# A change to a kernel

A Trainium2 kernel in Tile. Each change is traced through the code before it is run; then its result is given, and at the end why.

## The kernel

This version passes the check below. Parts that the changes do not touch are left out, as marked.

~~~python
import struct
from contextlib import ExitStack
import concourse.bass as bass
import concourse.tile as tile
from concourse import mybir
from concourse.bass import ds
from concourse.masks import make_identity
from concourse._compat import with_exitstack
F32 = mybir.dt.float32
BF16 = mybir.dt.bfloat16
I32 = mybir.dt.int32
U16 = mybir.dt.uint16
# ... lines 13 to 20 left out
P = 128
# ... lines 22 to 25 left out
def common_path(
# ... lines 27 to 35 left out
    b1: bass.AP,
# ... lines 37 to 42 left out
):
    nc = tc.nc
    N, C = x.shape
    E = src.shape[0]
    HC = W.shape[1]
    D = a.shape[0] // 2
    H = HC // D
    HID = W1.shape[1]
    NX = Wg.shape[1]
    KC = C // P
    KH = HID // P
    EPS = 1e-5
    SLOPE = 0.2
    NB = -(-N // P)
# ... lines 57 to 60 left out
    ND, NC, WIN = 14, 4, 40
    NR = WIN - ND
    NS = NC * P
    T = ND + NC
    HT = T // 3
    TW = HC + 2 * H
    FB = 4
    NPH = -(-NB // FB)
    G = P // 4
    RW = C + 4
# ... lines 71 to 75 left out
    const = ctx.enter_context(tc.tile_pool(name="const", bufs=1))
    dram = ctx.enter_context(tc.tile_pool(name="scratch", bufs=1, space=DRAM))
    dram4 = ctx.enter_context(tc.tile_pool(name="scratch4", bufs=4, space=DRAM))
    table = dram.tile([N, TW], F32, name="table")
    keys = dram.tile([NWIN, WIN], I32, name="keys")
# ... lines 81 to 93 left out
    before = const.tile([P, P], F32, name="before")
    nc.vector.tensor_scalar(before, iota_r, iota_p, None, op0=ALU.is_gt)
    ones = const.tile([P, P], F32, name="ones")
    nc.vector.memset(ones, 1.0)
    token = const.tile([P, NB], F32, name="token")
    nc.gpsimd.iota(token, pattern=[[P, NB]], base=0, channel_multiplier=1,
# ... lines 100 to 102 left out
    bd3 = const.tile([3, NX * C], BF16, name="bd3")
# ... lines 104 to 106 left out
    first_f = const.tile([P, NB + 1], F32, name="first_f")
    nc.gpsimd.iota(first_f[:, 0:1], pattern=[[0, 1]], base=0, channel_multiplier=KS,
                   allow_small_or_imprecise_dtypes=True)
    first = const.tile([P, NB + 1], I32, name="first")
    nc.gpsimd.iota(first[:, 0:1], pattern=[[0, 1]], base=0, channel_multiplier=KS)
    cnt = const.tile([P, NB], F32, name="cnt")
    late = const.tile([P, NB, 2], F32, name="late")
    bad = const.tile([P, 3], F32, name="bad")
    src_term = const.tile([P, NB, 2 * H, 3], BF16, name="src_term")
    def rows_of(b):
        return min(P, N - b * P)
    def rsqrt(pool, o, var, name):
        n = list(var.shape)
        ve = pool.tile(n, F32, name=name + "ve")
        nc.vector.tensor_scalar(ve, var, EPS, None, op0=ALU.add)
        gi = pool.tile(n, I32, name=name + "gi")
        nc.vector.tensor_single_scalar(gi, ve.bitcast(I32), 1, op=ALU.logical_shift_right)
        nc.vector.tensor_scalar(gi, gi, -1.0, float(0x5F375A00), op0=ALU.mult, op1=ALU.add)
        g = gi.bitcast(F32)
        sq = pool.tile(n, F32, name=name + "sq")
        for it in range(3):
            nc.vector.tensor_mul(sq, g, g)
            nc.vector.scalar_tensor_tensor(sq, sq, -0.5, ve, op0=ALU.mult, op1=ALU.mult)
            nc.vector.scalar_tensor_tensor(o if it == 2 else g, sq, 1.5, g, op0=ALU.add, op1=ALU.mult)
    def thirds(o, v, pool, name):
        piece = pool.tile([3, v.shape[-1]], BF16, name=name, bufs=1)
        for i in range(3):
            nc.vector.tensor_copy(piece, v)
            if i == 0:
                nc.vector.tensor_scalar(o, piece, ident[:3, 0:1], None, op0=ALU.mult)
            else:
                nc.vector.scalar_tensor_tensor(o, piece, ident[:3, i:i + 1], o, op0=ALU.mult, op1=ALU.add)
            if i < 2:
                nc.vector.tensor_sub(v, v, piece)
    with ExitStack() as edges:
        edges.enter_context(tc.manual_schedule())
        plan = []
        def at(slot, place, fn, *args):
            plan.append((slot, place, len(plan), fn, args))
        kp = edges.enter_context(tc.tile_pool(name="keyp", bufs=2))
        gp = edges.enter_context(tc.tile_pool(name="gath", bufs=6))
        ep = edges.enter_context(tc.tile_pool(name="edge", bufs=2))
        fc = edges.enter_context(tc.tile_pool(name="ffnc", bufs=1))
        fw = edges.enter_context(tc.tile_pool(name="ffnw", bufs=2))
        pfix = edges.enter_context(tc.tile_pool(name="pfix", bufs=1, space=PSUM))
        ps2 = edges.enter_context(tc.tile_pool(name="eps2", bufs=2, space=PSUM))
        pff = edges.enter_context(tc.tile_pool(name="pff", bufs=3, space=PSUM))
        fix = pfix.tile([P, 512], F32, name="fix")
        iota_ps = fix[:, :P]
        nc.vector.tensor_copy(iota_ps, iota_r)
# ... lines 157 to 166 stand in the diff
            nc.sync.dma_start(out=t[:, :E0], in_=v[:E0 * P].rearrange("(p c) -> p c", c=E0))
            return t
        src_i = load_edges("src_i", src, 0x1FFF)
        dst_i = load_edges("dst_i", dst, 0)
        if E > E0 * P:
            with nc.allow_non_contiguous_dma(reason="under 128 edges"):
                for t, v in ((src_i, src), (dst_i, dst)):
                    nc.sync.dma_start(out=t[:E - E0 * P, E0:E0 + 1],
                                      in_=v[E0 * P:].rearrange("(p c) -> p c", c=1))
        w_sb = sp.tile([P, KC, TW], F32, name="w_sb")
        nc.scalar.dma_start(out=w_sb[:, :, :HC], in_=W.rearrange("(k p) c -> p k c", p=P))
        a_bc = sp.tile([P, 2 * D], F32, name="a_bc")
        nc.scalar.dma_start(out=a_bc, in_=a.partition_broadcast(P))
        bias = sp.tile([P, TW], F32, name="bias")
        nc.scalar.dma_start(out=bias[:, :HC], in_=Wb.partition_broadcast(P))
        key0 = src_i
        keya = sp.tile([P, ES], F32, name="keya")
        keyb = sp.tile([P, ES], F32, name="keyb")
        flat = keys.rearrange("n w -> (n w)")
        filler = sp.tile([P, KS - ES], I32, name="filler")
        nc.gpsimd.memset(filler, 0x43FFE000)
        junk1 = sp.tile([P, H], F32, name="junk1")
# ... lines 189 to 192 left out
        def exchange(v, o, d, flip):
# ... lines 194 to 196 left out
            if n:
# ... lines 198 to 200 left out
                pairs.append((a4[:, :, 0, :], hi[0], b4[:, :, 0, :], hi[1]))
            r = ES - n
            if r > d:
# ... lines 204 to 207 left out
                pairs.append((v[:, lo0:lo1], hi[0], o[:, lo0:lo1], hi[1]))
# ... lines 209 to 214 left out
            for c0, c1 in stays:
                if c1 > c0:
                    nc.vector.tensor_copy(o[:, c0:c1], v[:, c0:c1])
        steps = []
        half = 1
        while half < ES:
            d, flip = half, True
            while d:
                steps.append((d, flip))
                d, flip = d // 2, False
            half *= 2
        bufs = [key0.bitcast(F32)] + [keyb if i % 2 == 0 else keya for i in range(len(steps))]
# ... lines 227 to 229 left out
        def keep_keys():
            nc.sync.dma_start(out=by_row[:, :ES], in_=bufs[-1].bitcast(I32))
        bias3 = sp.tile([3, TW], BF16, name="bias3")
        sq = sp.tile([P, KC, H], F32, name="sq")
        top = sp.tile([P, H], F32, name="top")
        junk2 = sp.tile([P, D], F32, name="junk2")
        def columns(k):
            v = bias if k == KC else w_sb[:, k, :]
            for h in range(H):
                for j, av in ((HC + h, a_bc[:, D:]), (HC + H + h, a_bc[:, :D])):
                    nc.vector.scalar_tensor_tensor(junk2, v[:, h * D:(h + 1) * D], 1.0, av,
                                                   op0=ALU.mult, op1=ALU.mult, accum_out=v[:, j:j + 1])
        def bound():
            nc.vector.tensor_mul(sq, w_sb[:, :, HC:HC + H], w_sb[:, :, HC:HC + H])
            p_sq = ps2.tile([P, 512], F32, name="pm")
            for k in range(KC):
                nc.tensor.matmul(p_sq[:, :H], ones, sq[:, k, :], start=(k == 0), stop=(k == KC - 1))
            nc.scalar.activation(top, p_sq[:, :H], AF.Sqrt, scale=1.001 * C)
        def bias_rows():
            nc.vector.tensor_add(bias[:, HC + H:], bias[:, HC + H:], bias[:, HC:HC + H])
            nc.vector.tensor_add(bias[:, HC + H:], bias[:, HC + H:], top)
            nc.vector.tensor_scalar(bias[:, HC:HC + H], top, -1.0, None, op0=ALU.mult)
# ... lines 252 to 304 stand in the diff
            for k in range(KC):
                nc.tensor.transpose(pT[:, k * P:(k + 1) * P], xn[:, k * P:(k + 1) * P], ident)
        def n_turned(b):
            xT = node["xT", b] = wp.tile([P, KC * P], F32, name="xT")
            nc.scalar.copy(xT, node.pop(("pT", b))[:, :KC * P])
        def n_project(b):
            pW = node["pW", b] = pff.tile([P, 512], F32, name="pf")
            xT = node.pop(("xT", b))
            nc.tensor.matmul(pW[:, :TW], ones_bf[:3, :], bias3, start=True, stop=False)
            for k in range(KC):
# ... lines 315 to 336 stand in the diff
            nc.vector.tensor_scalar(fac[:, :, 0, :], z_all, 1.0 - SLOPE, 0.0, op0=ALU.mult, op1=ALU.min)
            nc.vector.tensor_scalar(fac[:, :, 1, :], z_all, SLOPE - 1.0, 0.0, op0=ALU.mult, op1=ALU.min)
            nc.scalar.activation(facf, facf, AF.Exp)
        def node_terms():
            for i in range(3):
                nc.vector.tensor_copy(src_term[:, :, :, i], facf)
                if i < 2:
                    nc.vector.tensor_sub(facf, facf, src_term[:, :, :, i])
        for k in range(KC):
            early(0.1, columns, k)
        early(0.2, bound)
        early(0.3, columns, KC)
# ... lines 349 to 381 stand in the diff
            pre.close()
            wts = edges.enter_context(tc.tile_pool(name="wts", bufs=1))
            wt["w1"] = wts.tile([P, KC, HID], F32, name="w1_sb")
            nc.sync.dma_start(out=wt["w1"], in_=W1.rearrange("(k p) f -> p k f", p=P))
            wt["b1"] = wts.tile([P, KH], F32, name="b1_sb")
            wt["wg"] = wts.tile([P, KH, G], F32, name="wg_sb")
            nc.vector.memset(wt["wg"], 0.0)
            with nc.allow_non_contiguous_dma(reason="small loads"):
                nc.sync.dma_start(out=wt["b1"], in_=b1.rearrange("(j p) -> p j", p=P))
                nc.sync.dma_start(out=wt["wg"][:, :, :NX], in_=Wg.rearrange("(j p) e -> p j e", p=P))
            wt["bg"] = wts.tile([P, NX], F32, name="bg_bc")
            nc.sync.dma_start(out=wt["bg"], in_=bg.partition_broadcast(P))
            wt["wd"] = wts.tile([P, NX * KH * C], F32, name="wd_sb")
# ... lines 395 to 398 left out
        def expert_weights(e):
            wdv = wt["wd"].rearrange("p (e j c) -> p e j c", e=NX, c=C)
            nc.sync.dma_start(out=wdv[:, e], in_=Wd[e].rearrange("(j p) c -> p j c", p=P))
        def expert_bias():
            v = fw.tile([P, KH, 2 * P], F32, name="hT").rearrange("p j t -> p (j t)")[:3, :NX * C]
# ... lines 404 to 411 left out
        win, kept, rows, own, sums, res = {}, {}, {}, {}, {}, {}
        def window(b):
            win[b] = kp.tile([P, WIN], I32, name="win")
            seen["latest"] = "win"
            nc.gpsimd.indirect_dma_start(
                out=win[b], out_offset=None, in_=keys[:, :],
                in_offset=bass.IndirectOffsetOnAxis(ap=first[:, b:b + 1], axis=1))
        def measure(b):
            w = win[b].bitcast(F32)
            mine = kp.tile([P, WIN], F32, name="mine")
            mark = int(0x40000000 + ((b + 1) << 20))
            nc.vector.tensor_scalar(mine, w, of_bits(mark), None, op0=ALU.is_lt, op1=ALU.add,
                                    accum_out=cnt[:, b:b + 1])
            nc.vector.tensor_add(first_f[:, b + 1:b + 2], first_f[:, b:b + 1], cnt[:, b:b + 1])
# ... lines 426 to 432 stand in the diff
            nc.tensor.matmul(p_o[:, 1:2], ones, kept[b]["over"], start=True, stop=True)
        def split(b):
            w = win.pop(b)
            over, p_o = kept[b]["over"], kept[b]["po"]
            nc.vector.tensor_copy(late[:, b, :], p_o)
            base = late[:, b, 0:1]
            stop = kp.tile([P, 1], F32, name="stop")
            nc.vector.tensor_add(stop, base, over)
            rest_i = kp.tile([P, NR], I32, name="rest_i")
            nc.vector.tensor_single_scalar(rest_i, w[:, ND:], 0xFFFFF, op=ALU.bitwise_and)
            rest = kp.tile([P, NR + 1], F32, name="rest")
            nc.vector.tensor_scalar(rest[:, :NR], rest_i, 8192.0, None, op0=ALU.add)
            nc.vector.tensor_copy(rest[:, NR:], base)
            pick = kp.tile([P, NS], F32, name="pick")
            nc.vector.tensor_scalar(pick, iota_s, base, None, op0=ALU.is_ge)
            nc.vector.scalar_tensor_tensor(pick, iota_s, stop, pick, op0=ALU.is_lt, op1=ALU.mult)
            top_i = kp.tile([P, ND], I32, name="top_i")
# ... lines 450 to 458 stand in the diff
            nc.vector.tensor_scalar(cnt, late[:, :, 1], float(NS), None, op0=ALU.is_gt, op1=ALU.max,
                                    accum_out=bad[:, 1:2])
            p_bad = fix[:1, 488:491]
            nc.tensor.matmul(p_bad, ones[:, :1], bad, start=True, stop=True)
            odd_f = fc.tile([1, 1], F32, name="odd_f")
            nc.vector.tensor_reduce(odd_f, p_bad, AX.X, ALU.max)
            nc.vector.tensor_scalar(odd, odd_f, 0.0, None, op0=ALU.is_gt)
        def gather_late(b):
            k = kept[b]
            k["pm"] = ps2.tile([P, 512], F32, name="pm")
            pk = k["pm"][:, :NC * (NR + 1)].rearrange("p (c r) -> p c r", c=NC)
            for c in range(NC):
                nc.tensor.matmul(pk[:, c, :], k["pick"][:, c * P:(c + 1) * P], k["rest"], start=True, stop=True)
        def choose(b):
            k = kept[b]
            loc, dsti = k["loc"], k["dsti"]
            pk = k["pm"][:, :NC * (NR + 1)].rearrange("p (c r) -> p c r", c=NC)
            col = kp.tile([P, NC], F32, name="col")
            nc.vector.tensor_sub(col, slot_of, pk[:, :, NR])
            hit = kp.tile([P, NC, NR], F32, name="hit")
# ... lines 479 to 481 left out
            got = kp.tile([P, NC], F32, name="got")
            nc.vector.tensor_reduce(got, hit, AX.X, ALU.add)
            got_i = kp.tile([P, NC], I32, name="got_i")
            nc.vector.tensor_copy(got_i, got)
            nc.vector.tensor_single_scalar(dsti[:, ND:], got_i, 0x1FFF, op=ALU.bitwise_and)
            nc.vector.tensor_single_scalar(got_i, got_i, 13, op=ALU.logical_shift_right)
            nc.vector.tensor_scalar(loc[:, ND:], got_i, -1.0, None, op0=ALU.add)
        def spread(b):
            k = kept[b]
            pl = k.pop("pm")[:T, 512 - P:]
            nc.tensor.transpose(pl, k["loc"], ident)
            lT = kp.tile([T, P], BF16, name="lT")
            nc.scalar.copy(lT, pl)
            lrow = dram4.tile([T, P], BF16, name="lrow")
            nc.sync.dma_start(out=lrow, in_=lT)
            k["lbc"] = kp.tile([P, T * P], BF16, name="lbc")
            nc.sync.dma_start(out=k["lbc"], in_=lrow.rearrange("t p -> (t p)").partition_broadcast(P))
        def compare(b):
            lbc = kept[b]["lbc"]
            nc.vector.tensor_scalar(lbc, lbc, iota_p, None, op0=ALU.is_equal)
        def factors(b):
            k = kept[b]
            k["ps"] = ps2.tile([P, 512], F32, name="pm")
            p_s = k["ps"][:, :T * 2 * H * 3].rearrange("p (t c) -> p t c", t=T)
            lbc = k.pop("lbc")
            for t in range(T):
                nc.tensor.matmul(p_s[:, t], lbc[:, t * P:(t + 1) * P],
                                 src_term[:, b].rearrange("p a i -> p (a i)"), start=True, stop=True)
        def factor_sums(b):
            k = kept[b]
            k["fs"] = ep.tile([P, T, 2 * H], F32, name="fs")
            p_s = k.pop("ps")[:, :T * 2 * H * 3].rearrange("p (t a i) -> p t a i", t=T, i=3)
            nc.vector.tensor_reduce(k["fs"], p_s, AX.X, ALU.add)
        def fetch(b, q):
            wg = gp.tile([P, HT, TW], F32, name="wg")
            seen["latest"] = "wg"
            for t in range(HT):
                nc.gpsimd.indirect_dma_start(
                    out=wg[:, t, :], out_offset=None, in_=table[:, :],
                    in_offset=bass.IndirectOffsetOnAxis(ap=kept[b]["dsti"][:, q * HT + t:q * HT + t + 1], axis=0))
            rows[b, q] = [wg]
        def owned(b):
            r = rows_of(b)
            own[b] = ep.tile([P, 2, C], F32, name="own")
            nc.sync.dma_start(out=own[b][:r, 0, :], in_=x[b * P:b * P + r, :])
            nc.sync.dma_start(out=own[b][:r, 1, :], in_=table[b * P:b * P + r, :HC])
        def compare_back(b, q):
            hot = ep.tile([P, HT, P], F32, name="hot", bufs=3)
            nc.vector.tensor_tensor(hot, iota_ps.unsqueeze(1).to_broadcast([P, HT, P]),
                                    kept[b]["loc"][:, q * HT:(q + 1) * HT].unsqueeze(2).to_broadcast([P, HT, P]),
                                    op=ALU.is_equal)
            rows[b, q].append(hot)
        def weigh(b, q):
            wg = rows[b, q][0]
            ts = slice(q * HT, (q + 1) * HT)
            w0 = P + (b % 2) * T * H
            p_w = fix[:, w0:w0 + T * H].rearrange("p (t h) -> p t h", h=H)[:, ts, :]
            fe = ep.tile([P, HT, 2 * H], F32, name="fe")
            nc.vector.tensor_mul(fe, kept[b]["fs"][:, ts, :], wg[:, :, HC:])
            nc.vector.tensor_max(p_w, fe[:, :, :H], fe[:, :, H:])
            nc.scalar.copy(wg[:, :, HC:HC + H], p_w)
            wgv = wg[:, :, :HC].rearrange("p t (h d) -> p t h d", d=D)
            nc.vector.tensor_mul(wgv, wgv, p_w.unsqueeze(3).to_broadcast([P, HT, H, D]))
        def add_up(b, q):
            wg, hot = rows.pop((b, q))
            if q == 0:
                sums[b] = ps2.tile([P, HC + H], F32, name="p_a")
            for t in range(HT):
                nc.tensor.matmul(sums[b], hot[:, t, :], wg[:, t, :HC + H],
                                 start=(q == 0 and t == 0), stop=(q * HT + t == T - 1))
        def finish(b):
            kept.pop(b)
            r = rows_of(b)
# ... lines 555 to 562 left out
            xo, wo = own[b][:r, 0, :], own.pop(b)[:r, 1, :]
            p_a = sums.pop(b)
            lone = ep.tile([P, 1], F32, name="lone")
            nc.vector.tensor_scalar(lone[:r], p_a[:r, HC:HC + 1], 0.0, None, op0=ALU.is_equal)
            den = ep.tile([P, H], F32, name="den")
            nc.vector.tensor_scalar(den[:r], p_a[:r, HC:], lone[:r], None, op0=ALU.add)
            nc.vector.reciprocal(den[:r], den[:r])
            nc.vector.scalar_tensor_tensor(xo, wo, lone[:r], xo, op0=ALU.mult, op1=ALU.add)
            for h in range(H):
                hs = slice(h * D, (h + 1) * D)
                nc.vector.scalar_tensor_tensor(o[:, hs], p_a[:r, hs], den[:r, h:h + 1], xo[:, hs],
                                               op0=ALU.mult, op1=ALU.add)
            st = ep.tile([P, 6], F32, name="st2")
            nc.vector.bn_stats(st[:r], o[:, :C])
            nc.vector.bn_aggr(res[k]["mom"][:r, i, :], st[:r])
# ... lines 578 to 586 left out
        nc.vector.tensor_scalar(done, heads[:1], 1.0 / P, None, op0=ALU.mult)
        seen = {}
        idle = fc.tile([1, 1], F32, name="idle")
        def distinct(ins, group):
            if group in seen:
                tc.declare_no_dep(ins, group=group, reason="places are distinct")
            tc.add_to_no_dep_group(group, ins)
            seen[group] = 1
        def apart(group):
            if seen.get("latest") == group:
                nc.gpsimd.memset(idle, 0.0)
            seen["latest"] = group
        def normed(v, name):
            xn = fw.tile([P, C], F32, name=name)
            nc.scalar.activation(xn, v[:, :C], AF.Identity, bias=v[:, C:C + 1], scale=v[:, C + 1:C + 2])
# ... lines 602 to 680 left out
        def g_choose(k):
            bs = blocks_of(k)
            nb = len(bs)
            lg, mx = res[k].pop("lg")[:, :nb], res[k].pop("mx")[:, :nb]
            mxb = mx.unsqueeze(2).to_broadcast([P, nb, NX])
            sx = fw.tile([P, FB], F32, name="sx")[:, :nb]
            nc.vector.tensor_reduce(sx, lg, AX.X, ALU.add)
# ... lines 688 to 690 left out
            nc.vector.tensor_copy(res[k]["rows"][:, :nb, C + 2], mx)
# ... lines 692 to 696 left out
            r = rows_of(bs[-1])
            if r < P:
                nc.vector.memset(oh, 0.0)
            for b0, b1, rr in ((0, nb - 1, P), (nb - 1, nb, r)) if r < P else ((0, nb, P),):
                if b1 > b0:
                    nc.vector.tensor_tensor(oh[:rr, b0:b1], ordb[:rr, b0:b1], mxb[:rr, b0:b1], op=ALU.is_equal)
# ... lines 703 to 708 left out
        def g_place(k):
            nb = len(blocks_of(k))
            oh, pr = res[k].pop("oh"), res[k].pop("pr")
            p_bef = pr[:, :nb * NX].rearrange("p (b e) -> p b e", e=NX)
            p_tot = pr[:, 64:64 + nb * NX].rearrange("p (b e) -> p b e", e=NX)
            at = fw.tile([P, FB + 1, NX], F32, name="at")
# ... lines 715 to 721 left out
            nc.vector.tensor_reduce(place[:, :nb], at[:, :nb], AX.X, ALU.add)
            place_i = res[k]["place"] = fw.tile([P, FB], I32, name="place_i")
            nc.vector.tensor_copy(place_i[:, :nb], place[:, :nb])
        def g_send(k):
            place_i, rr = res[k].pop("place"), res[k].pop("rows")
            for i, b in enumerate(blocks_of(k)):
                r = rows_of(b)
                apart("rows")
                st = nc.gpsimd.indirect_dma_start(
                    out=by_expert[:, :], out_offset=bass.IndirectOffsetOnAxis(ap=place_i[:r, i:i + 1], axis=0),
                    in_=rr[:r, i, :], in_offset=None)
                distinct(st.ins, "rows")
        def pad_lists():
            end_i = fw.tile([1, NX], I32, name="end_i")
            nc.vector.tensor_copy(end_i, count[:1])
            for e in range(NX):
                _, eo = nc.values_load_multi_w_load_instructions(
                    end_i[:, e:e + 1], engines=[SP], min_val=0, max_val=SPARE - P,
                    skip_runtime_bounds_check_because="a list holds N rows at most")
                st = nc.sync.dma_start(out=by_expert[ds(eo[0], P), :], in_=blank)
                distinct(st.ins, "rows")
        def tabulate(k, n, last):
            if last:
                pad_lists()
            full_i = fw.tile([1, NX], I32, name="full_i")
            nc.vector.tensor_scalar(full_i, count[:1], float(P - 1 if last else 0), None, op0=ALU.add)
# ... lines 748 to 753 left out
            nc.vector.tensor_tensor_scan(upto[:, 1:], avail, avail, 0.0, op0=ALU.add, op1=ALU.max)
# ... lines 755 to 762 left out
            nc.vector.tensor_reduce(tab_f[:, 0, :], past[:, :, 1:], AX.X, ALU.add)
# ... lines 764 to 766 left out
            nc.vector.tensor_reduce(tab_f[:, 1, :], pickd, AX.X, ALU.add)
            nc.vector.tensor_add(tab_f[:, 1, :], tab_f[:, 1, :], iota_s[:1, :n])
            if last:
                spare = fw.tile([1, NMAX], F32, name="spare")[:, :n]
                nc.vector.tensor_scalar(spare, tab_f[:, 1, :], -1.0, float(SPARE // P), op0=ALU.mult, op1=ALU.add)
# ... lines 772 to 774 left out
            who = res[k]["who"] = fw.tile([1, NMAX, 2], I32, name="who")
            nc.vector.tensor_scalar(who[:, :n, 0], tab_f[:, 0, :], float(KH * C), None, op0=ALU.mult)
            nc.vector.tensor_scalar(who[:, :n, 1], tab_f[:, 0, :], float(C), None, op0=ALU.mult)
            where = res[k]["where"] = fw.tile([1, NMAX], I32, name="where")
            nc.vector.tensor_scalar(where[:, :n], tab_f[:, 1, :], float(P), None, op0=ALU.mult)
        def w_load(k, t0, nt):
            _, ro = nc.values_load_multi_w_load_instructions(
# ... lines 782 to 789 left out
        def w_turn(k, t0, nt):
            res[k]["wpT", t0] = turn(res[k].pop(("wxn", t0)))
        def w_turned(k, t0, nt):
            res[k]["wxT", t0] = turned(res[k].pop(("wpT", t0)), nt)
        def w_hidden(k, t0, nt, part):
            if part == 0:
                res[k]["whT", t0] = fw.tile([P, KH, 2 * P], F32, name="hT")
            xT = res[k]["wxT", t0] if part == 0 else res[k].pop(("wxT", t0))
            hidden(xT, res[k]["whT", t0], nt, range(part * KH // 2, (part + 1) * KH // 2))
        def w_expert(k, t0, i):
# ... lines 800 to 802 left out
            _, wo = nc.values_load_multi_w_load_instructions(
                who[0:1, t0 + i, 0:1], engines=[PE], min_val=0, max_val=(NX - 1) * KH * C,
                skip_runtime_bounds_check_because=reason)
            _, bo = nc.values_load_multi_w_load_instructions(
                who[0:1, t0 + i, 1:2], engines=[PE], min_val=0, max_val=(NX - 1) * C,
                skip_runtime_bounds_check_because=reason)
            py = res[k]["py", t0, i] = pff.tile([P, 512], F32, name="pf")
            nc.tensor.matmul(py[:, :C], ones_bf[:3, :], bd3[:, ds(bo[0], C)], start=True, stop=False)
            for j in range(KH):
                nc.tensor.matmul(py[:, :C], hT[:, j, i * P:(i + 1) * P],
                                 wt["wd"][:, ds(wo[0] + j * C, C)], start=False, stop=(j == KH - 1))
        def w_out(k, t0, i):
            sr = res[k]["sr", t0]
            if i == 0:
                idx = res[k]["idx", t0] = fw.tile([P, 2], I32, name="idx", bufs=4)
                nc.vector.tensor_copy(idx, sr[:, :, C + 3])
            y = res[k]["y", t0, i] = fw.tile([P, C], F32, name="y", bufs=3)
            nc.vector.scalar_tensor_tensor(y, res[k].pop(("py", t0, i))[:, :C], sr[:, i, C + 2:C + 3], sr[:, i, :C],
                                           op0=ALU.mult, op1=ALU.add)
        def w_send(k, t0, i):
            apart("out")
            st = nc.gpsimd.indirect_dma_start(
                out=out[:, :], out_offset=bass.IndirectOffsetOnAxis(ap=res[k]["idx", t0][:, i:i + 1], axis=0),
                in_=res[k].pop(("y", t0, i)), in_offset=None, bounds_check=N - 1, oob_is_err=False)
# ... lines 827 to 840 stand in the diff
            for q in range(3):
                at(u + q, 30, fetch, b, q)
                at(u + q + 1, 48, compare_back, b, q)
                at(u + q + 1, 50, weigh, b, q)
                at(u + q + 2, 32, add_up, b, q)
            at(u + 5, 14, finish, b)
        at(3 * NB + 1, 90, judge)
        worked = 0
        for k in range(NPH):
            bs = blocks_of(k)
            u = 3 * bs[-1] + 5
            last = k == NPH - 1
# ... lines 853 to 898 left out
        for _, _, _, fn, args in sorted(plan):
            fn(*args)
@with_exitstack
def gat_then_ffn_kernel(
# ... lines 903 to 911 left out
    b1: bass.AP,
# ... lines 913 to 917 left out
):
    keep = ctx.enter_context(tc.tile_pool(name="keep", bufs=1))
    odd = keep.tile([1, 1], I32, name="odd")
    common_path(tc, x, src, dst, W, Wb, a, W1, b1, Wg, bg, Wd, bd, out, odd)
    flag = tc.nc.values_load(odd[0:1, 0:1], min_val=0, max_val=1,
                             skip_runtime_bounds_check_because="a flag, 0 or 1")
    with tc.If(flag > 0):
        general_path(tc, x, src, dst, W, Wb, a, W1, b1, Wg, bg, Wd, bd, out)
@with_exitstack
def general_path(
# ... lines 928 to 936 left out
    b1: bass.AP,
# ... lines 938 to 942 left out
):
    nc = tc.nc
    N, C = x.shape
    E = src.shape[0]
    HC = W.shape[1]
    D = a.shape[0] // 2
    H = HC // D
    HID = W1.shape[1]
    NX = Wg.shape[1]
    KC = C // P
    KH = HID // P
    EPS = 1e-5
    SLOPE = 0.2
    NB = -(-N // P)
    NBP = NB + 1
    EC = -(-E // P)
    G = 4
    NT = -(-((EC * P + NBP * (P - 1)) // P) // G) * G
    DA = D + 1
    TW = H * DA + H
# ... lines 963 to 966 left out
    const = ctx.enter_context(tc.tile_pool(name="g_const", bufs=1))
    dram = ctx.enter_context(tc.tile_pool(name="g_scratch", bufs=1, space=DRAM))
    table = dram.tile([N, TW], F32, name="table")
    slots = dram.tile([P * NT, 2], I32, name="slots")
# ... lines 971 to 979 left out
    nc.vector.memset(eps_t, EPS)
# ... lines 981 to 987 left out
    loc = const.tile([P, NT], F32, name="loc")
# ... lines 989 to 992 left out
    def rows_of(b):
        return min(P, N - b * P)
    def norm_of(pool, stats_in, rows, name):
        st = pool.tile([P, len(stats_in), 6], F32, name=name + "st")
        for i, v in enumerate(stats_in):
            nc.vector.bn_stats(st[:rows, i, :], v)
        mv = pool.tile([P, 2], F32, name=name + "mv")
        nc.vector.bn_aggr(mv[:rows], st[:rows].rearrange("p a s -> p (a s)"))
        rs = pool.tile([P, 1], F32, name=name + "rs")
# ... lines 1002 to 1004 left out
    with ExitStack() as sort:
        sp = sort.enter_context(tc.tile_pool(name="g_sort", bufs=1))
# ... lines 1007 to 1030 left out
        before = sp.tile([P, P], F32, name="before")
        nc.vector.tensor_scalar(before, iota_r, iota_p, None, op0=ALU.is_gt)
# ... lines 1033 to 1037 left out
        for k in range(NBLK):
            c0, c1 = cuts[k], cuts[k + 1]
# ... lines 1040 to 1057 left out
        nc.tensor.matmul(p_pre, before, row, start=True, stop=True)
# ... lines 1059 to 1087 left out
        for k in range(NBLK):
            c0, c1 = cuts[k], cuts[k + 1]
# ... lines 1090 to 1103 left out
            for c in range(c0, c1):
                st = nc.gpsimd.indirect_dma_start(
# ... lines 1106 to 1112 left out
        wp = sort.enter_context(tc.tile_pool(name="g_projw", bufs=3))
        pps = sort.enter_context(tc.tile_pool(name="g_projps", bufs=2, space=PSUM))
# ... lines 1115 to 1120 left out
        for b in range(NB):
# ... lines 1122 to 1124 left out
            mv, rs = norm_of(wp, [xt[:r]], r, "n1")
            xn = wp.tile([P, C], F32, name="xn")
# ... lines 1127 to 1132 left out
            pW = pps.tile([P, HC], F32, name="pW")
            for k in range(KC):
                nc.tensor.matmul(pW[:r], xT[:, k, :r], w_sb[:, k, :], start=(k == 0), stop=(k == KC - 1))
            tb = wp.tile([P, TW], F32, name="tb")
# ... lines 1137 to 1140 left out
            junk = wp.tile([P, D], F32, name="junk")
            for h in range(H):
                nc.vector.scalar_tensor_tensor(junk[:r], tbv[:r, h, :D], 1.0, a_bc[:r, :D],
                                               op0=ALU.mult, op1=ALU.mult,
                                               accum_out=statev[:r, b, H + h:H + h + 1])
                nc.vector.scalar_tensor_tensor(junk[:r], tbv[:r, h, :D], 1.0, a_bc[:r, D:],
                                               op0=ALU.mult, op1=ALU.mult,
                                               accum_out=tb[:r, H * DA + h:H * DA + h + 1])
# ... lines 1149 to 1152 left out
    wts = ctx.enter_context(tc.tile_pool(name="g_wts", bufs=1))
# ... lines 1154 to 1167 left out
    with ExitStack() as edges:
        gp = edges.enter_context(tc.tile_pool(name="g_gath", bufs=3))
        ep = edges.enter_context(tc.tile_pool(name="g_edge", bufs=2))
# ... lines 1171 to 1174 left out
        def scores(t0):
# ... lines 1176 to 1195 left out
            _, blk_of = nc.values_load_multi_w_load_instructions(
# ... lines 1197 to 1251 left out
    with ExitStack() as fin:
        fp = fin.enter_context(tc.tile_pool(name="g_fin", bufs=4))
        for b in range(NB):
# ... lines 1255 to 1270 left out
            mv, rs = norm_of(fp, [av[:, h, :D] for h in range(H)], r, "n2")
            nc.vector.tensor_copy(norm2[:r, b, 0:1], mv[:r, 0:1])
            nc.vector.tensor_copy(norm2[:r, b, 1:2], rs[:r])
    with ExitStack() as ffn:
        fc = ffn.enter_context(tc.tile_pool(name="g_ffnc", bufs=1))
        fw = ffn.enter_context(tc.tile_pool(name="g_ffnw", bufs=2))
        fo = ffn.enter_context(tc.tile_pool(name="g_ffno", bufs=3))
# ... lines 1278 to 1282 left out
        for b0 in range(0, NB, 4):
# ... lines 1284 to 1288 left out
            for b, r in zip(bs, rows):
                xn = fo.tile([P, C], F32, name="xn2", bufs=6)
# ... lines 1291 to 1348 left out
                    py = q2.tile([P, 2, C], F32, name="py")
# ... lines 1350 to 1359 left out
def kernel(**inputs):
# ... lines 1361 to 1367 left out
    for name in _INS:
        a = _np.ascontiguousarray(inputs[name])
        arrays[f"in_{name}_dram"] = a
        args.append(nc.dram_tensor(f"in_{name}_dram", a.shape, _mybir.dt.from_np(a.dtype), kind="ExternalInput").ap())
    for i, (shape, dtype) in enumerate(_OUTS):
        dt = _mybir.dt.from_np(_np.dtype(dtype))
        args.append(nc.dram_tensor(f"out_{i}_dram", shape, dt, kind="ExternalOutput").ap())
# ... lines 1375 to 1379 left out
~~~

## The check

Each version is built for the chip and then run in the instruction-level simulator with its race detector on. The run must end, and the outputs must be finite and agree with the reference within bounds. A version can fail by a data race, a semaphore race, a deadlock, NaN or inf, wrong values, a read of memory that it has not written, or a refusal by the build. The simulator fills memory that was never written with NaN and refuses most reads of bytes that still belong to an earlier tile. Tile gives a tile its slot at its first write; tiles of one tag take their slots in the order in which the code first writes them, while other ready work may be reordered; a deadlock over slots is found when the kernel is built.

## Change 1, to the kernel above

~~~diff
--- before.py
+++ after.py
@@ -157,10 +157,10 @@
         pre = ExitStack()
         sp = pre.enter_context(tc.tile_pool(name="sort", bufs=1))
         wp = pre.enter_context(tc.tile_pool(name="projw", bufs=3))
-        gpool = pre.enter_context(tc.tile_pool(name="projg", bufs=4))
+        gpool = pre.enter_context(tc.tile_pool(name="projg", bufs=3))
         def early(t, fn, *args):
             at((t - TG) / TS, 0, fn, *args)
-        TG, TS = 106.0, 2.0
+        TG, TS = 104.0, 2.0
         def load_edges(name, v, fill):
             t = sp.tile([P, ES], I32, name=name)
             nc.gpsimd.memset(t[:, E0:], fill)
@@ -252,53 +252,58 @@
             nc.vector.tensor_scalar(junk1, top, SPREAD / 2, None, op0=ALU.is_gt, op1=ALU.max,
                                     accum_out=bad[:, 2:3])
             thirds(bias3, bias[:3], sp, "bias_p")
-        sizes = [8, 8, 8, 8, 8, 5]
-        sizes.append(NB - sum(sizes))
-        GB = max(sizes)
-        heads_of = [sum(sizes[:g]) for g in range(len(sizes))]
-        group = [(b0, n) for b0, n in zip(heads_of, sizes) for _ in range(n)]
+        CH, ACT_ST = 4, 16
         z_all = sp.tile([P, NB, H], F32, name="z_all")
+        mv = sp.tile([P, NB, 2], F32, name="mv")
+        rs = sp.tile([P, NB], F32, name="rs")
+        nm = sp.tile([P, NB], F32, name="nm")
         node = {}
-        def load_x(b0):
-            nb = group[b0][1]
-            xg = node["xg", b0] = gpool.tile([P, GB, C], F32, name="xg", bufs=3)
-            nf = nb if rows_of(b0 + nb - 1) == P else nb - 1
-            if nf < nb:
-                nc.gpsimd.memset(xg[:, nf:nb], 0.0)
+        def load_x(name, b0):
+            n = min(NB, b0 + CH) - b0
+            xg = node[name, b0] = gpool.tile([P, CH, C], F32, name=name)
+            nf = n if rows_of(b0 + n - 1) == P else n - 1
+            if nf < n:
+                nc.gpsimd.memset(xg[:, nf:n], 0.0)
                 b = b0 + nf
                 nc.sync.dma_start(out=xg[:rows_of(b), nf, :], in_=x[b * P:b * P + rows_of(b), :])
-            nc.sync.dma_start(out=xg[:, :nf], in_=x[b0 * P:(b0 + nf) * P, :].rearrange("(t p) c -> p t c", p=P))
+            if nf:
+                nc.sync.dma_start(out=xg[:, :nf], in_=x[b0 * P:(b0 + nf) * P, :].rearrange("(t p) c -> p t c", p=P))
+        def chunk(name, b):
+            return node[name, b - b % CH][:, b % CH, :]
         def stats(b):
-            b0, i = group[b][0], b - group[b][0]
-            if i == 0:
-                node["mv", b0] = gpool.tile([P, GB, 2], F32, name="mv")
             st = wp.tile([P, 6], F32, name="st")
-            nc.vector.bn_stats(st, node["xg", b0][:, i, :])
-            nc.vector.bn_aggr(node["mv", b0][:, i, :], st)
-        def scales(b0):
-            nb = group[b0][1]
-            mv = node["mv", b0]
-            rs = node["rs", b0] = gpool.tile([P, GB], F32, name="rs")
-            nm = node["nm", b0] = gpool.tile([P, GB], F32, name="nm")
-            rs, nm = rs[:, :nb], nm[:, :nb]
-            ve = gpool.tile([P, GB], F32, name="n1ve")[:, :nb]
-            gi = gpool.tile([P, GB], I32, name="n1gi")[:, :nb]
-            sq = gpool.tile([P, GB], F32, name="n1sq")[:, :nb]
+            nc.vector.bn_stats(st, chunk("xs", b))
+            nc.vector.bn_aggr(mv[:, b, :], st)
+        sums_x = sp.tile([P, NB], F32, name="sums_x")
+        def act_sum(b):
+            junk = wp.tile([P, C], F32, name="junka", bufs=1)
+            nc.scalar.activation(junk, chunk("xs", b), AF.Identity, accum_out=sums_x[:, b:b + 1])
+        def act_mean(b, n):
+            nc.scalar.mul(mv[:, b:b + n, 0], sums_x[:, b:b + n], 1.0 / C)
+            nc.scalar.mul(sums_x[:, b:b + n], sums_x[:, b:b + n], -(C ** -1.5))
+        def act_var(b):
+            junk = wp.tile([P, C], F32, name="junka", bufs=1)
+            nc.scalar.activation(junk, chunk("xs", b), AF.Square, scale=C ** -0.5,
+                                 bias=sums_x[:, b:b + 1], accum_out=mv[:, b, 1:2])
+        def scales(b0, b1):
+            n = b1 - b0
+            r, m = rs[:, b0:b1], nm[:, b0:b1]
+            ve = sp.tile([P, NB], F32, name="n1ve")[:, :n]
+            gi = sp.tile([P, NB], I32, name="n1gi")[:, :n]
+            sq = sp.tile([P, NB], F32, name="n1sq")[:, :n]
             g = gi.bitcast(F32)
-            yield nc.vector.tensor_scalar(ve, mv[:, :nb, 1], EPS, None, op0=ALU.add)
+            yield nc.vector.tensor_scalar(ve, mv[:, b0:b1, 1], EPS, None, op0=ALU.add)
             yield nc.vector.tensor_single_scalar(gi, ve.bitcast(I32), 1, op=ALU.logical_shift_right)
             yield nc.vector.tensor_scalar(gi, gi, -1.0, float(0x5F375A00), op0=ALU.mult, op1=ALU.add)
             for it in range(3):
                 yield nc.vector.tensor_mul(sq, g, g)
                 yield nc.vector.scalar_tensor_tensor(sq, sq, -0.5, ve, op0=ALU.mult, op1=ALU.mult)
-                yield nc.vector.scalar_tensor_tensor(rs if it == 2 else g, sq, 1.5, g,
+                yield nc.vector.scalar_tensor_tensor(r if it == 2 else g, sq, 1.5, g,
                                                      op0=ALU.add, op1=ALU.mult)
-            yield nc.vector.scalar_tensor_tensor(nm, mv[:, :nb, 0], -1.0, rs, op0=ALU.mult, op1=ALU.mult)
+            yield nc.vector.scalar_tensor_tensor(m, mv[:, b0:b1, 0], -1.0, r, op0=ALU.mult, op1=ALU.mult)
         def n_xn(b):
-            b0, i = group[b][0], b - group[b][0]
             xn = node["xn", b] = wp.tile([P, C], F32, name="xn", bufs=4)
-            nc.scalar.activation(xn, node["xg", b0][:, i, :], AF.Identity,
-                                 bias=node["nm", b0][:, i:i + 1], scale=node["rs", b0][:, i:i + 1])
+            nc.scalar.activation(xn, chunk("xg", b), AF.Identity, bias=nm[:, b:b + 1], scale=rs[:, b:b + 1])
         def n_turn(b):
             pT = node["pT", b] = ps2.tile([P, 512], F32, name="pm")
             xn = node.pop(("xn", b))
@@ -315,22 +320,21 @@
                 nc.tensor.matmul(pW[:, :TW], xT[:, k * P:(k + 1) * P], w_sb[:, k, :],
                                  start=False, stop=(k == KC - 1))
         def n_row(b):
-            b0, i = group[b][0], b - group[b][0]
-            if i == 0:
-                node["tb", b0] = gpool.tile([P, GB, TW], F32, name="tb", bufs=2)
-            nc.scalar.copy(node["tb", b0][:, i, :], node.pop(("pW", b))[:, :TW])
-        def n_store(b, n):
-            b0, i = group[b][0], b - group[b][0]
-            tb = node["tb", b0][:, i:i + n]
-            nc.scalar.copy(z_all[:, b:b + n, :], tb[:, :, HC + H:])
+            if b % CH == 0:
+                node["tb", b] = gpool.tile([P, CH, TW], F32, name="tb")
+            nc.scalar.copy(chunk("tb", b), node.pop(("pW", b))[:, :TW])
+        def n_store(b0):
+            n = min(NB, b0 + CH) - b0
+            tb = node["tb", b0][:, :n]
+            nc.scalar.copy(z_all[:, b0:b0 + n, :], tb[:, :, HC + H:])
             nc.scalar.activation(tb[:, :, HC + H:], tb[:, :, HC:HC + H], AF.Exp, scale=SLOPE)
             nc.scalar.activation(tb[:, :, HC:HC + H], tb[:, :, HC:HC + H], AF.Exp)
-            r = rows_of(b + n - 1)
+            r = rows_of(b0 + n - 1)
             nf = n if r == P else n - 1
             if nf:
-                nc.scalar.dma_start(out=table[b * P:(b + nf) * P, :].rearrange("(t p) c -> p t c", p=P), in_=tb[:, :nf])
+                nc.scalar.dma_start(out=table[b0 * P:(b0 + nf) * P, :].rearrange("(t p) c -> p t c", p=P), in_=tb[:, :nf])
             if nf < n:
-                nc.scalar.dma_start(out=table[(b + nf) * P:(b + nf) * P + r, :], in_=tb[:r, nf, :])
+                nc.scalar.dma_start(out=table[(b0 + nf) * P:(b0 + nf) * P + r, :], in_=tb[:r, nf, :])
         fac = sp.tile([P, NB, 2, H], F32, name="fac")
         facf = fac.rearrange("p b a h -> p b (a h)")
         def node_factors():
@@ -349,33 +353,43 @@
         early(9.1, bias_rows)
         early(6, make_keys)
         early(7, keep_gaps)
-        SORT, NODE = 1.4, 1.7
+        SORT, NODE, XN0 = 1.5, 1.45, 21.0
         for i, (d, flip) in enumerate(steps):
             early(8 + SORT * i, exchange, bufs[i], bufs[i + 1], d, flip)
         early(8 + SORT * len(steps), keep_keys)
         early(60, lambda: nc.sync.dma_start(out=by_expert[SPARE:, :], in_=blank))
+        when = {}
+        n1, n2, n3 = 8, 28, 48 - ACT_ST
+        for b in range(n3):
+            when[b] = 4.5 + 0.6 * b if b < n1 else 10 + 1.0 * (b - n1) if b < n2 else 31 + 1.2 * (b - n2)
+            early(when[b], stats, b)
+        when[48] = 31 + 1.2 * (n3 - n2)
+        early(when[48], stats, 48)
+        for j, b in enumerate(range(n3, 48)):
+            t = 11 + 1.5 * j
+            when[b] = t
+            early(t, act_sum, b)
+            c = b % CH
+            if c == CH - 1:
+                early(t + 0.1, act_mean, b - c, CH)
+            early(11 + 1.5 * (j - c + CH) + 0.7 + 1.5 * c, act_var, b)
+        for b0 in range(0, NB, CH):
+            early(max(0.05 + 0.001 * b0, when[b0] - 9), load_x, "xs", b0)
+        for c0, c1, t in ((0, n1, 9.4), (n1, n2, 30.2), (n2, NB, 56)):
+            todo = scales(c0, c1)
+            for i in range(13):
+                early(t + (0.02 if c0 == 0 else 0.3) * i, next, todo, None)
         for b in range(NB):
-            b0, n = group[b]
-            e = b0 + n - 1
-            t = 5 + NODE * b
-            if b == b0:
-                early(max(0.05, t - 10), load_x, b0)
-            early(t, stats, b)
-            if b == e:
-                todo = scales(b0)
-                for i in range(13):
-                    early(t + 0.1 + 0.25 * i, next, todo, None)
-            t = 5 + NODE * e + 4 + NODE * (b - b0)
+            t = XN0 + NODE * b
+            if b % CH == 0:
+                early(max(0.06, t - 12), load_x, "xg", b)
             early(t, n_xn, b)
             early(t + 1.0, n_turn, b)
-            early(t + 2.4, n_turned, b)
-            early(t + 3.8, n_project, b)
-            early(t + 7.0, n_row, b)
-            mid = b0 + n // 2
-            if b == mid - 1:
-                early(t + 7.1, n_store, b0, mid - b0)
-            if b == e:
-                early(t + 7.1, n_store, mid, b0 + n - mid)
+            early(t + 2.2, n_turned, b)
+            early(t + 3.4, n_project, b)
+            early(t + 6.0, n_row, b)
+            if b % CH == CH - 1 or b == NB - 1:
+                early(t + 6.1, n_store, b - b % CH)
         early(TG - 0.8, node_factors)
         early(TG - 0.5, node_terms)
         def weights():
@@ -426,7 +440,9 @@
             nc.vector.tensor_copy(first[:, b + 1:b + 2], first_f[:, b + 1:b + 2])
             over = kp.tile([P, 1], F32, name="over")
             nc.vector.tensor_scalar(over, cnt[:, b:b + 1], float(-ND), 0.0, op0=ALU.add, op1=ALU.max)
-            kept[b] = {"over": over}
+            dsti = kp.tile([P, T], I32, name="dsti", bufs=5)
+            nc.vector.tensor_single_scalar(dsti[:, :ND], win[b][:, :ND], 0x1FFF, op=ALU.bitwise_and)
+            kept[b] = {"over": over, "dsti": dsti}
         def prefix(b):
             p_o = kept[b]["po"] = fix[:, 480 + 2 * (b % 4):482 + 2 * (b % 4)]
             nc.tensor.matmul(p_o[:, 0:1], before, kept[b]["over"], start=True, stop=True)
@@ -450,9 +466,7 @@
             nc.vector.tensor_single_scalar(top_i, w[:, :ND], 13, op=ALU.logical_shift_right)
             loc = kp.tile([P, T], F32, name="loc", bufs=5)
             nc.vector.tensor_scalar(loc[:, :ND], top_i, float(0x20000 + b * P), None, op0=ALU.subtract)
-            dsti = kp.tile([P, T], I32, name="dsti", bufs=5)
-            nc.vector.tensor_single_scalar(dsti[:, :ND], w[:, :ND], 0x1FFF, op=ALU.bitwise_and)
-            kept[b].update(loc=loc, dsti=dsti, rest=rest, pick=pick)
+            kept[b].update(loc=loc, rest=rest, pick=pick)
         def judge():
             nc.vector.tensor_scalar(cnt, cnt, float(WIN - 1), None, op0=ALU.is_gt, op1=ALU.max,
                                     accum_out=bad[:, 0:1])
@@ -827,14 +841,14 @@
             distinct(st.ins, "out")
         for b in range(NB):
             u = 3 * b
-            at(u - 9, 46, window, b)
-            at(u - 6, 24, measure, b)
-            at(u - 6, 43, prefix, b)
-            at(u - 5, 12, split, b)
-            at(u - 5, 40, gather_late, b)
-            at(u - 4, 16, choose, b)
-            at(u - 3, 40, spread, b)
-            at(u - 1, 26, compare, b)
+            at(u - 6, 46, window, b)
+            at(u - 4, 24, measure, b)
+            at(u - 4, 43, prefix, b)
+            at(u - 3, 12, split, b)
+            at(u - 3, 40, gather_late, b)
+            at(u - 2, 16, choose, b)
+            at(u - 2, 40, spread, b)
+            at(u, 9, compare, b)
             at(u, 42, factors, b)
             at(u + 1, 10, factor_sums, b)
             at(u + 3, 62, owned, b)
~~~

### Trace

1. The hunks in order.
- `projg` goes from 4 to 3 bufs, and `TG` from 106 to 104.
- The groups are replaced by chunks of `CH` = 4. `mv`, `rs`, `nm` and `sums_x` become whole-run tiles in `sp` (bufs=1). x is loaded twice, under tags `xs` and `xg`. ScalarE computes the statistics of 16 blocks (`act_sum`, `act_mean`, `act_var`, tag `junka`, bufs=1). `n1ve`, `n1gi`, `n1sq` move to `sp`.
- `n_row` and `n_store` work per chunk, and `tb` has 3 slots.
- The `early` times are new.
- `dsti[:, :ND]` moves from `split` to `measure`.
- The per-block `at` slots move later.

2. NB. The old sizes sum to 45 plus a remainder. The new code has `early(when[48], stats, 48)` and reads `when[b0]` for b0 in `range(0, NB, CH)`, so NB = 49 fits. The lines with the shapes are left out. With NB = 49 the chunks are 0, 4, ..., 48, and the last has n = 1. For it `nf` may be 0, and `if nf:` guards the empty DMA. n3 = 32, so ScalarE takes blocks 32 to 47.

3. Tag `xs`, 3 slots. Loads are written at `when[b0] - 9`, floored near 0.05:
- Chunk 0 at 0.05, chunk 4 at 0.054, chunk 8 at 1, chunk 12 at 5, chunk 16 at 9, chunk 20 at 13, chunk 24 at 17, chunk 28 at 22.
- Chunk 32: when = 11, load at 2. Chunk 36: when = 17, load at 8. Chunk 40: 23, load at 14. Chunk 44: 29, load at 20.
- Chunk 48: when = 31 + 1.2·4 = 35.8, load at 26.8.

The first-write order is 0, 4, 8, 32, 12, 36, 16, 20, 40, 24, 44, 28, 48. Each load from the fourth on waits for a slot to be released.

4. Does the `xs` order close a cycle with VectorE and ScalarE order? VectorE reads chunks 0, 4, 8, 12, 16, 20, 24, 28, 48 in that order. ScalarE reads 32 (11 to 22.2), 36 (17 to 28.2), 40 (23 to 34.2), 44 (29 to 40.2), since `act_var` of c = 3 is at 11 + 1.5(j0 + 4) + 5.2.
Assume the strictest case, that tile k waits for tile k−3:
- 32←0, 12←4, 36←8 (stats 11 at 13).
- 16←32: `act_var(35)` at 22.2 needs only 36 ahead of it on ScalarE, plus `n_xn(0)` at 21.
- 20←12, 40←36, 24←16, 44←20 (stats 23 at 25).
- 28←40 (34.2), 48←24.

In this strictest case 40←36 closes a cycle: `act_sum(40)` at 23 needs chunk 40 and is ahead of `act_var(39)` at 28.2 on ScalarE. The `n_xn` instructions interleaved on ScalarE and the shared `nc.sync` queue remain to be traced.

5. Tag `xg`, 3 slots, loads on `nc.sync` at t − 12: chunk 0 at 9, 4 at 14.8, 8 at 20.6, 12 at 26.4, 16 at 32.2, 20 at 38, 24 at 43.8. Chunk 12 needs `n_xn(3)` at 25.35, and chunk 16 needs `n_xn(7)` at 31.15. Each release is written before the load that needs it, and the same 1.05 margin holds to the last chunk.

6. Sync queue in written order: xs 0, 4, 8, 32, 12, 36, xs16 (t = 9), xg0 (t = 9), xs20 (13), xs40 (14), xg4 (14.8), xs24, xs44, xg8.
xs16 has time `when[16] - 9` = 18 − 9 = 9.0, and xg0 has `21.0 - 12` = 9.0. The sort key is `(slot, place, len(plan))`, and the `xs` loop is appended first, so xs16 is written before xg0.

7. Which slot does xs16 get? After xs36 the three slots hold 32, 12, 36 (they replaced 0, 4, 8). Chunk 12 is released by `stats(15)` at 17 on VectorE, which needs nothing later. If Tile takes any free slot, xs16 waits only for that. Under strict rotation it waits for `act_var(35)` at 22.2, which on ScalarE follows `n_xn(0)` at 21, which needs xg0, behind xs16 on sync: a cycle, if queue order is the written order. The free-pool case is followed next, since allocation is from a pool of free slots.

8. Free-pool case, slots {32, 36, 16}. xg0 loads. xs20 waits for 16 (`stats(19)` at 21) or 32. Then {36, 20, free after 32 at 22.2}: `act_var(35)` needs xg0, which is loaded, so 32 is released and xs40 gets it. xg4 follows. xs24 takes the slot of 20 (`stats(23)`). Slots are {36, 40, 24}. xs44 needs 36 (`act_var(39)` at 28.2, after `n_xn(4)` at 26.8, with xg4 loaded), or 24. xg8 follows. xs28 needs a release from {40, 44, 24 or 36}, one of which comes free. xg12 follows `n_xn(3)`. xs48 takes 28's slot or 40's (34.2). `n_xn(8)` at 32.6 needs `scales(8, 28)` (30.2 to 33.8), which needs stats up to 27, all reachable. Queues drain without a cycle.

9. Who writes `rs` and `nm` before `n_xn` reads them?
- `scales(0, 8)`: 13 steps from 9.4 at 0.02, ending 9.64, after `stats(7)` at 8.7. `n_xn(0)` is at 21.
- `scales(8, 28)`: steps at 30.2 + 0.3i. The generator yields 3 + 9 + 1 = 13 instructions. `r` is written by i = 11 at 33.5 and `m` by i = 12 at 33.8.
- `n_xn(8)` is written at 21 + 1.45·8 = 32.6, before both.

The loop `for ... in sorted(plan): fn(*args)` traces `n_xn(8)` before the writes of `rs[:, 8:28]` and `nm[:, 8:28]`. Dependencies follow traced order, so this read of `nm[:, 8:9]` and `rs[:, 8:9]` has no earlier writer, and the later writes are ordered after it. This corrects step 8, where `n_xn(8)` was taken to wait for `scales`. It does not wait. `n_xn(9)` at 34.05 comes after 33.8 and is served.

10. What the columns hold. `rs` and `nm` got their slots at 9.6, with only columns 0 to 7 written. Column 8 in `sp` was never written by these tiles. The activation reads it as bias and scale. That is a read of unwritten memory. If let through, NaN fills `xn` of block 8, then `table` rows 1024 to 1151 and `z_all`.

11. Third group: `scales(28, 49)` runs 56 to 59.6, and `n_xn(28)` is at 61.6. Its inputs are complete at 40.2. The `n1ve` tiles of the three calls do not overlap in time.

12. ScalarE statistics. `act_mean(32, 4)` at 15.6 follows `act_sum(35)` at 15.5, and `act_var(32)` is at 17.7. (x·C^−0.5 − sum·C^−1.5)² summed over C gives the variance, so the arithmetic is right.

13. Edge phase. The last `n_store(48)` is at 90.6 + 6.1 = 96.7, before `node_factors` at 103.2. `keep_keys` time depends on `len(steps)`, whose ES is left out. `window(0)` is at slot −6, t = 92. `dsti` is live from u − 4 to `fetch` at u + 2, at most 3 tiles of 5. `compare` at (u, 9) precedes `factors` at (u, 42).

14. Weighing. The read of `rs[:, 8:9]` and `nm[:, 8:9]` before their writers follows from traced order and occurs on every schedule. A slot deadlock at build would come earlier but needs strict slot rotation, which the free-pool trace does not show. The run is forecast to stop at `n_xn(8)` on unwritten memory, with NaN as the next likely report.

Verdict before the run: it reads memory that it has not written, or goes out of bounds (chance of passing: 4 in 100).

### Result

The version read memory that it had not written, or went out of bounds.

~~~text
RuntimeError: Attempt to read data for sbuf tensor nm_163 (id: 39) accessed memory that's uninitialized
~~~

## Trying a fix

Step 9 found this fault. The tensor `nm_163` is the tile `nm`; `n_xn(8)`, at 32.6, reads its column 8 before the last step of `scales(8, 28)`, at 33.8. A repair must finish that call after `stats(27)`, at 29, and preferably before `stats(28)`, at 31, which depends on another `xs` load.

~~~diff
--- before.py
+++ after.py
@@ -376,8 +376,8 @@
         for b0 in range(0, NB, CH):
             early(max(0.05 + 0.001 * b0, when[b0] - 9), load_x, "xs", b0)
-        for c0, c1, t in ((0, n1, 9.4), (n1, n2, 30.2), (n2, NB, 56)):
+        for c0, c1, t in ((0, n1, 9.4), (n1, n2, 29.2), (n2, NB, 56)):
             todo = scales(c0, c1)
             for i in range(13):
-                early(t + (0.02 if c0 == 0 else 0.3) * i, next, todo, None)
+                early(t + (0.02 if c0 == 0 else 0.1) * i, next, todo, None)
         for b in range(NB):
             t = XN0 + NODE * b
~~~

The thirteen steps now run from 29.2 to 30.4, after `stats(27)` at 29.0 and before `n_xn(8)` at 32.6. They also precede `stats(28)` at 31, so ScalarE's wait does not reach back to `xs` chunk 28 and its slot. The third group ends at 57.2, before `n_xn(28)` at 61.6. No space is added. The edge phase, which the stop hid, and the slots of `pm` are the remaining risk. Chance of passing: 80 in 100.

The patched version passed the check.

The pass confirms that the steps from 29.2 to 30.4 write columns 8 to 27 before `n_xn(8)` reads column 8; the patched version was not run on a chip. It cures the fault. It gives up the wider spacing of the steps, in the third group too, which needed no change. Neither part was tested alone. By the times, a start of 29.2 with the old step of 0.3 would end at 32.8, still after `n_xn(8)` at 32.6, while 30.2 with a step of 0.1 would end at 31.4, before it.

## Why change 1 failed

The plan is traced in sorted time order (`for _, _, _, fn, args in sorted(plan): fn(*args)`), and a read is ordered only after writes traced before it; this comes from the code's structure, and the runs bear it out. Only block 8 falls in the gap, since `n_xn(9)` is at 34.05.

The kernel before the change was protected by fixed offsets: `scales` ended at t + 0.1 + 0.25·12 = t + 3.1, and the group's first `n_xn` came at t + 4.

The code settles that a chip would be harmed too (not run): block 8 would be normalised with stale SBUF bytes as bias and scale, spoiling `table` rows 1024 to 1151.

The trace in hindsight. Step 9 decided it, and its times hold. Step 8 was false where it said "`n_xn(8)` at 32.6 needs `scales(8, 28)`", as step 9 corrected. The slot cycle feared in step 7 did not arise: the failing version built and ran as far as the read, and the patched version, with the same load times and 3 bufs, passed. Step 2's NB = 49 rested on left-out shapes, step 8 on a guess about slot choice, and step 13 left the time of `keep_keys` open because ES is left out.

To carry over. When a change retimes a hand-sorted plan, compute for each multi-step producer the time of its last write and compare it with the time of the first reader of that slice. A whole-run tile written in column ranges needs this check once per range.
